# A change to a kernel

A Trainium2 kernel in raw Bass. Each change is traced through the code before it is run; then its result is given, and at the end why.

## The inputs

The reference program's inputs, by name, type and shape:

~~~text
x: float32 [8, 1024, 128]
adj: int32 [1024, 1024]
L0_gnn_Wq: float32 [128, 128]
L0_gnn_bq: float32 [128]
L0_gnn_Wk: float32 [128, 128]
L0_gnn_bk: float32 [128]
L0_gnn_Wv: float32 [128, 128]
L0_gnn_bv: float32 [128]
L0_gnn_Wo: float32 [128, 128]
L0_gnn_bo: float32 [128]
L0_gnn_gamma: float32 [128]
L0_gnn_beta: float32 [128]
L1_gnn_wq: float32 [128, 128]
L1_gnn_bq: float32 [128]
L1_gnn_wk: float32 [128, 128]
L1_gnn_bk: float32 [128]
L1_gnn_wv: float32 [128, 128]
L1_gnn_bv: float32 [128]
L1_gnn_wo: float32 [128, 128]
L1_gnn_bo: float32 [128]
~~~

## The kernel

This version passes the check below.

~~~python
from collections import namedtuple
from contextlib import ExitStack
import concourse.bass as bass
from concourse import mybir
F32 = mybir.dt.float32
F32R = mybir.dt.float32r
BF16 = mybir.dt.bfloat16
I8 = mybir.dt.int8
I32 = mybir.dt.int32
ALU = mybir.AluOpType
ACT = mybir.ActivationFunctionType
AX_X = mybir.AxisListType.X
P = 128
HEADS = 4
HD = P // HEADS
RING = 8
STAGE = 4
CLIP = 10.0
MASKED = -1e30
EPS = 1e-5
UNITS = 32
PAIRS = 16
DMA = 16
STACK_DMAS = 16
Batch = namedtuple("Batch", "layer par g b turn first at")
def uses_of(batch, prev, nxt):
    order = []
    if prev is not None:
        order += (["R1"] if prev.layer else []) + ["Wo1"]
    if nxt is not None:
        order += ["X0", "X1", "Q0", "Q1", "K0", "K1"]
    if batch is not None and batch.layer:
        order += ["R0"]
    if nxt is not None:
        order += ["V0", "V1"]
    if batch is not None:
        order += ["Wo0"]
    return order
def wait(eng, sem, n):
    if isinstance(n, int) and n <= 0:
        return
    eng.wait_ge(sem, n)
def wait_alone(eng, sem, n, passed):
    wait(eng, sem, n)
    if not isinstance(n, int):
        eng.sem_inc(passed, 1)
def adj_block_kernel(
    nc, x, adj, wq0, bq0, wk0, bk0, wv0, bv0, wo0, bo0, gamma, beta,
    wq1, bq1, wk1, bk1, wv1, bv1, wo1, bo1, out, x1_dram,
):
    B, N, F = x.shape
    T = N // P
    assert F == P and T == 8 and B == 8
    SCALE = float(HD) ** -0.5
    HALF = N // 2
    x_view = x.rearrange("b (t p) f -> b p t f", p=P)
    x1_view = x1_dram.rearrange("b (t p) f -> b p t f", p=P)
    out_view = out.rearrange("b (t p) f -> b p t f", p=P)
    def one(view, b):
        return view[bass.ds(b, 1)].rearrange("o p t f -> (o p) t f")
    with ExitStack() as ctx:
        def sb(name, shape, dt=F32):
            return ctx.enter_context(nc.sbuf_tensor(name, shape, dt))
        def sem(name):
            return ctx.enter_context(nc.semaphore(name))
        clip_mask = sb("clip_mask", [P, T, N], I8)
        bias_mask = sb("bias_mask", [P, T, N], BF16)
        q_stack = [sb(f"q_stack{i}", [P, HEADS, N], F32R) for i in range(2)]
        k_stack = [sb(f"k_stack{i}", [P, HEADS, N], F32R) for i in range(2)]
        v_tok = [sb(f"v_tok{i}", [P, T, P]) for i in range(2)]
        stage = sb("stage", [P, STAGE, N])
        ring = sb("ring", [P, RING, N])
        x_in = sb("x_in", [P, T, P])
        x_t = sb("x_t", [P, N])
        hi = {"Q": sb("q_hi", [P, N], F32R), "K": sb("k_hi", [P, N], F32R)}
        lo = {"Q": sb("q_lo", [P, N], F32R), "K": sb("k_lo", [P, N], F32R)}
        x_res = sb("x_res", [P, T, P])
        x_bo = sb("x_bo", [P, T, P])
        y = [sb(f"y{i}", [P, T, P]) for i in range(2)]
        b_rows = y[1][0:1, :, :].rearrange("p t f -> p (t f)")
        norm_row = sb("norm_row", [P, 2, HALF])
        scaled = sb("scaled", [P, 2, HALF])
        ctx_t = sb("ctx_t", [P, 2, HALF])
        w_t = sb("w_t", [P, 2, 4, P])
        b_cols = sb("b_cols", [P, 4])
        b_all = sb("b_all", [P, 6, P])
        ident = sb("ident", [P, P])
        ident_bf = sb("ident_bf", [P, P], BF16)
        ones = sb("ones", [P, P])
        row_max = sb("row_max", [P, 2, UNITS])
        row_sum = sb("row_sum", [P, 2, UNITS])
        inv_sum = sb("inv_sum", [P, 16])
        stats = sb("stats", [P, T, 6])
        moments = sb("moments", [P, T, 2])
        rstd = sb("rstd", [P, T])
        power = sb("power", [P, T])
        score = ctx.enter_context(nc.psum_tensor("score", [P, 2, N], F32))
        acc = ctx.enter_context(nc.psum_tensor("acc", [P, 3, HALF], F32))
        work = ctx.enter_context(nc.psum_tensor("work", [P, HALF], F32))
        consts_made = sem("consts_made")
        weights_loaded = sem("weights_loaded")
        rows_loaded = sem("rows_loaded")
        adj_loaded = [sem(f"adj_loaded{i}") for i in range(4)]
        weights_turned = sem("weights_turned")
        weights_placed = sem("weights_placed")
        bias_scaled = sem("bias_scaled")
        mask_biased = sem("mask_biased")
        mask_turned = sem("mask_turned")
        mask_clipped = sem("mask_clipped")
        xin_loaded = sem("xin_loaded")
        xres_loaded = sem("xres_loaded")
        q_stacked = sem("q_stacked")
        k_stacked = sem("k_stacked")
        first_k_stacked = sem("first_k_stacked")
        stored = [sem(f"stored{i}") for i in range(2)]
        work_ready = sem("work_ready")
        work_read = sem("work_read")
        hi_ready = sem("hi_ready")
        xbo_ready = sem("xbo_ready")
        l0_scores = sem("l0_scores")
        l0_clipped = sem("l0_clipped")
        l0_exped = sem("l0_exped")
        l0_sums = sem("l0_sums")
        l0_ctx = sem("l0_ctx")
        l0_lned = sem("l0_lned")
        l0_inv = sem("l0_inv")
        l0_scaled = sem("l0_scaled")
        l0_summed = sem("l0_summed")
        l1_scores = sem("l1_scores")
        l1_masked = sem("l1_masked")
        l1_exped = sem("l1_exped")
        l1_turned = sem("l1_turned")
        l1_copied0 = sem("l1_copied0")
        l1_copied1 = sem("l1_copied1")
        l1_ctx = sem("l1_ctx")
        l1_recip = sem("l1_recip")
        l1_inv = sem("l1_inv")
        l1_expanded = sem("l1_expanded")
        l1_normed = sem("l1_normed")
        stats_made = sem("stats_made")
        moments_made = sem("moments_made")
        ln_steps = sem("ln_steps")
        waits_passed = {e: sem(f"waits_passed_{e}") for e in ("sp", "dve", "pool")}
        def ln_base(m):
            return 1 + (11 * m.b if m.layer == 0 else 11 * B + 4 * m.b)
        def moments_base(m):
            return 2 * m.b if m.layer == 0 else 2 * B + m.b
        def use(m, prev, nxt, name):
            return m.at + uses_of(m, prev, nxt).index(name) + 1
        def on_dve(u):
            return u % 4 != 3
        def stack(eng, passed, m, which, first_use):
            dst = (q_stack if which == "Q" else k_stack)[m.par]
            done = q_stacked if which == "Q" else k_stacked if eng is nc.sync else first_k_stacked
            slots = (hi, hi, lo, lo) if which == "Q" else (hi, lo, hi, lo)
            wait_alone(eng, work_read, first_use + 1, passed)
            if m.layer == 0:
                wait_alone(eng, l0_scores, UNITS * (m.b - 1), passed)
            else:
                wait_alone(eng, l0_scores, UNITS * B - UNITS * (1 if m.first else 0), passed)
                wait_alone(eng, l1_scores, UNITS * (m.b - 1), passed)
            for j, part in enumerate(slots):
                for h in range(HEADS):
                    eng.dma_start(dst[HD * j:HD * j + HD, h, :].bitcast(F32),
                                 part[which][HD * h:HD * h + HD, :].bitcast(F32)).then_inc(done, DMA)
        def wait_stacked(eng, which, m, batches):
            if which == "Q":
                wait(eng, q_stacked, DMA * STACK_DMAS * (m.g + batches))
            elif isinstance(m.g, int) and m.g + batches <= 1:
                wait(eng, first_k_stacked, DMA * STACK_DMAS * (m.g + batches))
            else:
                wait(eng, k_stacked, DMA * STACK_DMAS * (m.g + batches - 1))
        def walk(eng, body, prologue, epilogue):
            at0 = 8
            def batch(layer, par, b, turn):
                if layer == 0:
                    at = at0 if isinstance(b, int) and b == 0 else at0 - 1 + 10 * b
                else:
                    at = at0 - 1 + 10 * B if isinstance(b, int) and b == 0 else at0 - 2 + 10 * B + 12 * b
                return Batch(layer, par, b + B * layer, b, turn, isinstance(b, int) and b == 0, at)
            prologue(batch(0, 0, 0, 0))
            for layer in range(2):
                before = batch(0, 1, B - 1, B // 2 - 1) if layer else None
                body(batch(layer, 0, 0, 0), before, batch(layer, 1, 1, 0))
                with eng.Fori(0, (B - 2) // 2) as i:
                    odd, even = batch(layer, 1, 2 * i + 1, i), batch(layer, 0, 2 * i + 2, i + 1)
                    body(odd, batch(layer, 0, 2 * i, i), even)
                    body(even, odd, batch(layer, 1, 2 * i + 3, i + 1))
                last = batch(layer, 1, B - 1, B // 2 - 1)
                body(last, batch(layer, 0, B - 2, B // 2 - 1), batch(1, 0, 0, 0) if layer == 0 else None)
            epilogue(last)
        def setup_bank(i):
            return work[:, :] if i % 4 == 3 else acc[:, i % 4, :]
        def last_at():
            return 8 - 2 + 10 * B + 12 * (B - 1) + 4
        TAIL = range(UNITS, UNITS + 7)
        def at_once(m):
            return m.layer == 1 and m.first
        block = ctx.enter_context(nc.Block())
        @block.sync
        def _(sp):
            for half in stored:
                sp.sem_inc(half, DMA)
            w_in = x_t[:, :].rearrange("p (l m f) -> p l m f", l=2, m=4)
            for i, w in enumerate((wq0, wk0, wv0, wo0, wq1, wk1, wv1, wo1)):
                sp.dma_start(w_in[:, i // 4, i % 4, :], w).then_inc(weights_loaded, DMA)
            sp.dma_start(x_in[:, :, :], x_view[0]).then_inc(xin_loaded, DMA)
            adj_view = adj.rearrange("(t p) k -> p t k", p=P)
            adj_in = ring[:, :, :].bitcast(I32)
            for i, loaded in enumerate(adj_loaded):
                sp.dma_start(adj_in[:, 2 * i:2 * i + 2, :], adj_view[:, 2 * i:2 * i + 2, :]).then_inc(loaded, DMA)
            def store(m):
                target = x1_view if m.layer == 0 else out_view
                wait_alone(sp, ln_steps, ln_base(m) + (11 if m.layer == 0 else 4), waits_passed["sp"])
                sp.dma_start(one(target, m.b), y[m.par][:, :, :]).then_inc(stored[m.par], DMA)
            def body(m, prev, nxt):
                if nxt is not None:
                    wait_alone(sp, hi_ready, 4 * m.g + 4, waits_passed["sp"])
                    if nxt.layer == 1:
                        wait_alone(sp, stored[nxt.par], DMA * (nxt.turn + 2), waits_passed["sp"])
                    source = x_view if nxt.layer == 0 else x1_view
                    sp.dma_start(x_in[:, :, :], one(source, nxt.b)).then_inc(xin_loaded, DMA)
                    stack(sp, waits_passed["sp"], nxt, "Q", use(m, prev, nxt, "Q0"))
                    stack(sp, waits_passed["sp"], nxt, "K", use(m, prev, nxt, "K0"))
                if prev is not None:
                    store(prev)
            def prologue(m):
                stack(sp, waits_passed["sp"], m, "Q", 3)
            def epilogue(m):
                store(m)
                for half in stored:
                    sp.wait_ge(half, DMA * (B + 1))
            walk(sp, body, prologue, epilogue)
        @block.tensor
        def _(pe):
            def fill(n):
                wait(pe, work_read, n - 1)
            def turn_tile(out, tile):
                return pe.transpose(out, tile, ident[:, :])
            def turn_weights(layer):
                for m in range(4):
                    mm = turn_tile(score[:, 0, layer * HALF + m * P:layer * HALF + (m + 1) * P],
                                   x_t[:, (layer * 4 + m) * P:(layer * 4 + m + 1) * P])
                mm.then_inc(weights_turned, 1)
            def spread_rows():
                pe.wait_ge(rows_loaded, DMA * 10)
                for i, (a, b) in enumerate(((0, 4), (4, 6))):
                    pe.matmul(score[:, 1, i * HALF:i * HALF + (b - a) * P], ones[0:1, :], b_rows[0:1, a * P:b * P],
                              start=True, stop=True).then_inc(weights_turned, 1)
            def prep(m, name, n, bank=work[:, :]):
                half = int(name[1])
                cols = slice(half * HALF, (half + 1) * HALF)
                if m.layer == 0 and m.first:
                    wait(pe, work_read, n - 4)
                else:
                    fill(n)
                if name[0] == "X":
                    if half == 0:
                        pe.wait_ge(xin_loaded, DMA * (m.g + 1))
                    for t in range(4):
                        mm = turn_tile(bank[:, t * P:(t + 1) * P], x_in[:, 4 * half + t, :])
                elif name[0] == "V":
                    for t in range(4):
                        mm = pe.matmul(bank[:, t * P:(t + 1) * P], x_t[:, (4 * half + t) * P:(4 * half + t + 1) * P],
                                       w_t[:, m.layer, 2, :], start=True, stop=True)
                else:
                    mm = pe.matmul(bank, w_t[:, m.layer, "QK".index(name[0]), :], x_t[:, cols],
                                   start=True, stop=True)
                mm.then_inc(work_ready, 1)
            def project(m, half, n):
                fill(n)
                if m.layer == 0:
                    pe.wait_ge(l0_summed, 14 * m.b + 7 * (half + 1))
                else:
                    pe.wait_ge(l1_normed, 2 * m.b + half + 1)
                for t in range(4):
                    mm = pe.matmul(work[:, t * P:(t + 1) * P], ctx_t[:, half, t * P:(t + 1) * P],
                                   w_t[:, m.layer, 3, :], start=True, stop=True)
                mm.then_inc(work_ready, 1)
            def turn_inverse(m, half, n):
                fill(n)
                pe.wait_ge(l1_expanded, 2 * m.b + half + 1)
                for t in range(4):
                    mm = turn_tile(work[:, t * P:(t + 1) * P], norm_row[:, 0, t * P:(t + 1) * P])
                mm.then_inc(work_ready, 1)
            def scores(m, u):
                if u == 0:
                    wait_stacked(pe, "Q", m, 1)
                    wait_stacked(pe, "K", m, 1)
                    if m.layer == 0 and m.first:
                        pe.wait_ge(mask_clipped, T)
                    if m.layer == 1 and m.first:
                        pe.wait_ge(l0_clipped, UNITS * B)
                qs, ks = q_stack[m.par], k_stack[m.par]
                if m.layer == 0:
                    wait(pe, l0_clipped, UNITS * m.b + u - 1)
                    half, kt, hp = u // 16, u // 2 % 8, u % 2
                    for i in range(2):
                        h = 2 * hp + i
                        mm = pe.matmul(score[:, u % 2, i * HALF:(i + 1) * HALF], ks[:, h, kt * P:(kt + 1) * P],
                                       qs[:, h, half * HALF:(half + 1) * HALF], start=True, stop=True)
                    mm.then_inc(l0_scores, 1)
                else:
                    wait(pe, l1_masked, UNITS * m.b + u - 1)
                    qt, h = u // 4, u % 4
                    for i in range(2):
                        mm = pe.matmul(score[:, u % 2, i * HALF:(i + 1) * HALF], qs[:, h, qt * P:(qt + 1) * P],
                                       ks[:, h, i * HALF:(i + 1) * HALF], start=True, stop=True)
                    mm.then_inc(l1_scores, 1)
            def pair(m, p):
                pe.wait_ge(l0_exped, UNITS * m.b + 2 * p + 2)
                for what in range(2):
                    if (what == 0) == (p == 0):
                        wait(pe, l0_lned, PAIRS * m.b + p)
                    else:
                        wait(pe, l0_scaled, PAIRS * m.b + (p - 1 if p else 0))
                    bank = (2 * p + what) % 3
                    for h in range(HEADS):
                        u = 2 * p + h // 2
                        w = v_tok[m.par][:, p % 8, HD * h:HD * h + HD] if what else ones[:, 0:HD]
                        mm = pe.matmul(acc[HD * h:HD * h + HD, bank, :], w,
                                       ring[:, u % RING, (h % 2) * HALF:(h % 2 + 1) * HALF],
                                       start=True, stop=True)
                    mm.then_inc(l0_ctx if what else l0_sums, 1)
            def turn(m, u):
                pe.wait_ge(l1_exped, UNITS * m.b + u + 1)
                if m.first and u == 0:
                    pe.wait_ge(l0_lned, PAIRS * B)
                    pe.wait_ge(l0_scaled, PAIRS * B)
                for c in range(2):
                    wait(pe, (l1_copied0, l1_copied1)[c], UNITS * m.b + u)
                    for t in range(4):
                        mm = turn_tile(acc[:, c, t * P:(t + 1) * P],
                                       stage[:, u % STAGE, (4 * c + t) * P:(4 * c + t + 1) * P])
                    mm.then_inc(l1_turned, 1)
            def context(m, qt, part):
                if part == 0:
                    pe.wait_ge(l1_copied0, UNITS * m.b + 4 * qt + 4)
                    pe.wait_ge(l1_copied1, UNITS * m.b + 4 * qt + 4)
                    if qt % 4 == 0:
                        wait(pe, l1_normed, 2 * m.b + qt // 4)
                for kt in ((0, 1, 2), (3, 4, 5), (6, 7))[part]:
                    for h in range(HEADS):
                        mm = pe.matmul(acc[HD * h:HD * h + HD, 2, (qt % 4) * P:(qt % 4 + 1) * P],
                                       v_tok[m.par][:, kt, HD * h:HD * h + HD],
                                       ring[:, (4 * qt + h) % RING, kt * P:(kt + 1) * P],
                                       start=(kt == 0), stop=(kt == T - 1))
                if part == 2:
                    mm.then_inc(l1_ctx, 1)
            def attend(m, s):
                if m.layer == 0:
                    if s % 2 and 5 <= s <= 35:
                        pair(m, (s - 5) // 2)
                else:
                    if 3 <= s < UNITS + 3:
                        turn(m, s - 3)
                    if 7 <= s < UNITS + 6 and (s - 7) % 4 < 3:
                        context(m, (s - 7) // 4, (s - 7) % 4)
            PREP_AT = {10: "X0", 11: "X1", 12: "Q0", 14: "Q1", 16: "K0", 18: "K1", 22: "V0", 24: "V1"}
            def body(m, prev, nxt):
                if at_once(m):
                    for s in TAIL:
                        attend(prev, s)
                for s in range(UNITS):
                    scores(m, s)
                    if prev is not None:
                        if not at_once(m):
                            attend(prev, s + UNITS)
                        if prev.layer and s == 5:
                            turn_inverse(prev, 1, use(m, prev, nxt, "R1"))
                        if s == 8:
                            project(prev, 1, use(m, prev, nxt, "Wo1"))
                    attend(m, s)
                    if nxt is not None and s in PREP_AT:
                        prep(nxt, PREP_AT[s], use(m, prev, nxt, PREP_AT[s]))
                    if m.layer and s == 20:
                        turn_inverse(m, 0, use(m, prev, nxt, "R0"))
                    if s == 27:
                        project(m, 0, use(m, prev, nxt, "Wo0"))
            def prologue(m):
                pe.wait_ge(consts_made, 5)
                pe.wait_ge(weights_loaded, DMA * 8)
                turn_weights(0)
                turn_weights(1)
                for i, name in enumerate(("X0", "X1", "Q0", "Q1", "K0", "K1", "V0", "V1")):
                    if name == "Q0":
                        pe.wait_ge(weights_placed, 1)
                        pe.wait_ge(work_read, 2)
                    prep(m, name, i + 1, setup_bank(i))
                spread_rows()
                score_bf = score[:, :, :].bitcast(BF16).rearrange("p a (c n) -> p (a c) n", c=2)
                pe.wait_ge(mask_biased, T)
                pe.wait_ge(weights_placed, 4)
                for kt in range(T):
                    wait(pe, mask_clipped, kt - 3)
                    for qt in range(T):
                        mm = pe.transpose(score_bf[:, kt % 4, qt * P:(qt + 1) * P],
                                          bias_mask[:, qt, kt * P:(kt + 1) * P], ident_bf[:, :])
                    mm.then_inc(mask_turned, 1)
            def epilogue(m):
                for s in range(UNITS, UNITS + 6):
                    attend(m, s)
                turn_inverse(m, 1, last_at() + 1)
                project(m, 1, last_at() + 2)
            walk(pe, body, prologue, epilogue)
        @block.vector
        def _(dve):
            def place_weights(layer):
                dve.wait_ge(weights_turned, layer + 1)
                turned = score[:, 0, layer * HALF:(layer + 1) * HALF]
                dve.tensor_scalar(w_t[:, layer, 0, :], turned[:, 0:P], SCALE, None, ALU.mult)
                dve.tensor_copy(w_t[:, layer, 1:4, :],
                                turned[:, P:4 * P].rearrange("p (m f) -> p m f", m=3)).then_inc(weights_placed, 1)
            def place_rows():
                for i, (a, b) in enumerate(((0, 4), (4, 6))):
                    dve.wait_ge(weights_turned, 3 + i)
                    dve.tensor_copy(b_all[:, a:b, :],
                                    score[:, 1, i * HALF:i * HALF + (b - a) * P].rearrange("p (m f) -> p m f", f=P))\
                       .then_inc(weights_placed, 1)
            adj_in = ring[:, :, :].bitcast(I32)
            score_bf = score[:, :, :].bitcast(BF16).rearrange("p a (c n) -> p (a c) n", c=2)
            def bias_masks():
                for t in range(T):
                    if t % 2 == 0:
                        dve.wait_ge(adj_loaded[t // 2], DMA)
                    dve.tensor_scalar(bias_mask[:, t, :], adj_in[:, t, :], 0.0, MASKED, ALU.is_equal, ALU.mult)\
                       .then_inc(mask_biased, 1)
            def clip_masks():
                for kt in range(T):
                    dve.wait_ge(mask_turned, kt + 1)
                    dve.tensor_scalar(clip_mask[:, kt, :], score_bf[:, kt % 4, :], -2 * CLIP, CLIP,
                                      ALU.max, ALU.add).then_inc(mask_clipped, 1)
            def low_part(m, name, n, bank=work[:, :]):
                which, half = name[0], int(name[1])
                cols = slice(half * HALF, (half + 1) * HALF)
                k = ("Q0", "Q1", "K0", "K1").index(name)
                dve.wait_ge(hi_ready, 4 * m.g + k + 1)
                c = 2 * m.layer + "QK".index(which)
                dve.scalar_tensor_tensor(out=lo[which][:, cols], in0=bank, scalar=b_cols[:, c:c + 1],
                                         in1=hi[which][:, cols].bitcast(F32), op0=ALU.add, op1=ALU.subtract)\
                   .then_inc(work_read, 1)
            def take_v(m, half, n, bank=work[:, :]):
                dve.wait_ge(work_ready, n)
                if m.layer == 0:
                    wait(dve, l0_ctx, PAIRS * (m.b - 1))
                else:
                    dve.wait_ge(l0_ctx, PAIRS * B - PAIRS * (1 if m.first else 0))
                    wait(dve, l1_ctx, T * (m.b - 1))
                dve.tensor_tensor(v_tok[m.par][:, 4 * half:4 * half + 4, :],
                                  bank.rearrange("p (t f) -> p t f", t=4),
                                  b_all[:, 2 + m.layer, :][:, None, :].to_broadcast([P, 4, P]), ALU.add)\
                   .then_inc(work_read, 1)
            def clip(m, u):
                dve.wait_ge(l0_scores, UNITS * m.b + u + 1)
                wait(dve, l0_exped, UNITS * m.b + u - STAGE + 1)
                half, kt = u // 16, u // 2 % 8
                dve.scalar_tensor_tensor(
                    out=stage[:, u % STAGE, :].rearrange("p (h n) -> p h n", h=2),
                    in0=score[:, u % 2, :].rearrange("p (h n) -> p h n", h=2), scalar=-CLIP,
                    in1=clip_mask[:, kt, half * HALF:(half + 1) * HALF][:, None, :].to_broadcast([P, 2, HALF]),
                    op0=ALU.max, op1=ALU.min).then_inc(l0_clipped, 1)
            def scale_pair(m, p):
                dve.wait_ge(l0_ctx, PAIRS * m.b + p + 1)
                dve.wait_ge(l0_inv, PAIRS * m.b + p + 1)
                half, kt = p // 8, p % 8
                if kt == 0:
                    target = ctx_t[:, half, :]
                else:
                    target = scaled[:, p % 2, :]
                    adds = 7 * half + kt - 1
                    wait(dve, l0_summed, 14 * m.b + adds - (1 if kt > 1 else 0))
                dve.tensor_tensor(target, acc[:, (2 * p + 1) % 3, :], norm_row[:, p % 2, :], ALU.mult)\
                   .then_inc(l0_scaled, 1)
            def mask_max(m, u):
                dve.wait_ge(l1_scores, UNITS * m.b + u + 1)
                wait_alone(dve, l1_turned, 2 * (UNITS * m.b + u - STAGE + 1), waits_passed["dve"])
                if m.first and u == 0:
                    dve.wait_ge(l0_exped, UNITS * B)
                dve.tensor_tensor_reduce(
                    out=stage[:, u % STAGE, :], in0=score[:, u % 2, :], in1=bias_mask[:, u // 4, :],
                    scale=-1.0, scalar=3e38, op0=ALU.add, op1=ALU.min,
                    accum_out=row_max[:, m.par, u:u + 1]).then_inc(l1_masked, 1)
            def copy_turned(m, u):
                dve.wait_ge(l1_turned, 2 * (UNITS * m.b + u + 1))
                wait(dve, l1_ctx, T * m.b + u // 4 - 1)
                dve.tensor_copy(ring[:, u % RING, HALF:N], acc[:, 1, :]).then_inc(l1_copied1, 1)
            def invert(m, half):
                dve.wait_ge(l1_exped, UNITS * m.b + 16 * (half + 1))
                wait(dve, l1_expanded, 2 * m.b + half)
                units = slice(16 * half, 16 * half + 16)
                dve.reciprocal(inv_sum[:, :], row_sum[:, m.par, units]).then_inc(l1_recip, 1)
                dve.wait_ge(l1_recip, 4 * m.b + 2 * half + 1)
                dve.scalar_tensor_tensor(out=inv_sum[:, :], in0=row_max[:, m.par, units], scalar=-0.5 * MASKED,
                                         in1=inv_sum[:, :], op0=ALU.is_lt, op1=ALU.mult).then_inc(l1_recip, 1)
            def normalise(m, half, n):
                dve.wait_ge(l1_ctx, T * m.b + 4 * (half + 1))
                dve.wait_ge(work_read, n)
                dve.tensor_tensor(ctx_t[:, half, :], acc[:, 2, :], norm_row[:, 1, :], ALU.mult).then_inc(l1_normed, 1)
            def add_residual(m, half, n):
                dve.wait_ge(work_ready, n)
                if half == 0:
                    dve.wait_ge(xbo_ready, m.g + 1)
                    wait(dve, stored[m.par], DMA * (m.turn + B // 2 * m.layer + 1))
                dve.tensor_tensor(y[m.par][:, 4 * half:4 * half + 4, :],
                                  work[:, :].rearrange("p (t f) -> p t f", t=4),
                                  x_bo[:, 4 * half:4 * half + 4, :], ALU.add).then_inc(work_read, 1)
            def layer_stats(m, which, n, part):
                if which == 0 and part == 0:
                    dve.wait_ge(work_read, n)
                    wait(dve, ln_steps, ln_base(m))
                elif part == 0:
                    dve.wait_ge(ln_steps, ln_base(m) + 7)
                for t in (2 * part, 2 * part + 1):
                    dve.bn_stats(stats[:, t, :], y[m.par][:, t, :]).then_inc(stats_made, 1)
                if part == 3:
                    wait_alone(dve, stats_made, T * (moments_base(m) + which + 1), waits_passed["dve"])
                    for t in range(T):
                        mm = dve.bn_aggr(moments[:, t, :], stats[:, t, :])
                    mm.then_inc(moments_made, 1)
            def attend(m, s, n_r=(None, None)):
                if m.layer == 0:
                    if s % 2 == 0 and 6 <= s <= 36:
                        scale_pair(m, (s - 6) // 2)
                else:
                    if 2 <= s < UNITS + 2 and on_dve(s - 2):
                        copy_turned(m, s - 2)
            LOW_AT = {12: "Q0", 14: "Q1", 16: "K0", 18: "K1"}
            V_AT = {22: 0, 24: 1}
            def body(m, prev, nxt):
                if at_once(m):
                    for s in TAIL:
                        attend(prev, s)
                for s in range(UNITS):
                    (mask_max if m.layer else clip)(m, s)
                    if prev is not None:
                        if not at_once(m):
                            attend(prev, s + UNITS)
                        if prev.layer and s == 1:
                            invert(prev, 1)
                        if prev.layer and s == 5:
                            normalise(prev, 1, use(m, prev, nxt, "R1"))
                        if s == 8:
                            add_residual(prev, 1, use(m, prev, nxt, "Wo1"))
                        if 9 <= s < 13:
                            layer_stats(prev, 0, use(m, prev, nxt, "Wo1"), s - 9)
                        if prev.layer == 0 and 22 <= s < 26:
                            layer_stats(prev, 1, None, s - 22)
                    if nxt is not None:
                        if s in LOW_AT:
                            low_part(nxt, LOW_AT[s], use(m, prev, nxt, LOW_AT[s]))
                        if s in V_AT:
                            take_v(nxt, V_AT[s], use(m, prev, nxt, f"V{V_AT[s]}"))
                    if m.layer and s == 17:
                        invert(m, 0)
                    if m.layer and s == 21:
                        normalise(m, 0, use(m, prev, nxt, "R0"))
                    if s == 27:
                        add_residual(m, 0, use(m, prev, nxt, "Wo0"))
                    attend(m, s)
            def prologue(m):
                place_weights(0)
                dve.wait_ge(rows_loaded, DMA * 10)
                dve.tensor_scalar(b_cols[:, 0:4:2], b_cols[:, 0:4:2], SCALE, None, ALU.mult).then_inc(bias_scaled, 1)
                place_weights(1)
                for i, name in enumerate(("Q0", "Q1", "K0", "K1")):
                    low_part(m, name, 3 + i, setup_bank(2 + i))
                place_rows()
                dve.wait_ge(weights_placed, 4)
                for half in range(2):
                    take_v(m, half, 7 + half, setup_bank(6 + half))
                bias_masks()
                clip_masks()
            def epilogue(m):
                for s in range(UNITS, UNITS + 2):
                    attend(m, s)
                invert(m, 1)
                normalise(m, 1, last_at() + 1)
                add_residual(m, 1, last_at() + 2)
                for part in range(4):
                    layer_stats(m, 0, last_at() + 2, part)
            walk(dve, body, prologue, epilogue)
        @block.scalar
        def _(act):
            for i, v in enumerate((bq0, bk0, bq1, bk1)):
                act.dma_start(b_cols[:, i:i + 1], v.rearrange("(d a) -> d a", a=1)).then_inc(rows_loaded, DMA)
            for i, v in enumerate((bo0, bo1, bv0, bv1, gamma, beta)):
                act.dma_start(b_rows[0:1, i * P:(i + 1) * P], v.rearrange("(a d) -> a d", a=1)).then_inc(rows_loaded, DMA)
            act.preload_act_table_set("natural_log_exp_and_others")
            def take_x(half, n, bank=work[:, :]):
                act.wait_ge(work_ready, n)
                act.activation(x_t[:, half * HALF:(half + 1) * HALF], bank, ACT.Copy).then_inc(work_read, 1)
            def high_part(m, name, n, bank=work[:, :]):
                which, half = name[0], int(name[1])
                act.wait_ge(work_ready, n)
                wait_stacked(act, which, m, 0)
                c = 2 * m.layer + "QK".index(which)
                act.activation(hi[which][:, half * HALF:(half + 1) * HALF], bank, ACT.Identity,
                               bias=b_cols[:, c:c + 1]).then_inc(hi_ready, 1)
            def exp0(m, u):
                act.wait_ge(l0_clipped, UNITS * m.b + u + 1)
                wait(act, l0_ctx, PAIRS * m.b + u // 2 - 3)
                act.activation(ring[:, u % RING, :], stage[:, u % STAGE, :], ACT.Exp).then_inc(l0_exped, 1)
            def log_sums(m, p):
                act.wait_ge(l0_sums, PAIRS * m.b + p + 1)
                wait(act, l0_scaled, PAIRS * m.b + p - 1)
                act.activation(norm_row[:, p % 2, :], acc[:, (2 * p) % 3, :], ACT.Ln).then_inc(l0_lned, 1)
            def inverse_sums(m, p):
                act.wait_ge(l0_lned, PAIRS * m.b + p + 1)
                act.activation(norm_row[:, p % 2, :], norm_row[:, p % 2, :], ACT.Exp, scale=-1.0).then_inc(l0_inv, 1)
            def exp1(m, u):
                act.wait_ge(l1_masked, UNITS * m.b + u + 1)
                act.activation(stage[:, u % STAGE, :], stage[:, u % STAGE, :], ACT.Exp,
                               bias=row_max[:, m.par, u:u + 1], scale=-1.0,
                               accum_out=row_sum[:, m.par, u:u + 1]).then_inc(l1_exped, 1)
            def copy_turned(m, u, c):
                act.wait_ge(l1_turned, 2 * (UNITS * m.b + u) + c + 1)
                wait(act, l1_ctx, T * m.b + u // 4 - 1)
                act.activation(ring[:, u % RING, c * HALF:(c + 1) * HALF], acc[:, c, :], ACT.Copy)\
                   .then_inc((l1_copied0, l1_copied1)[c], 1)
            def take_inverse(m, half, n):
                act.wait_ge(work_ready, n)
                wait(act, l1_normed, 2 * m.b + half)
                act.activation(norm_row[:, 1, :], work[:, :], ACT.Copy).then_inc(work_read, 1)
            def attend(m, s):
                if m.layer == 1 and 1 <= s < UNITS + 1:
                    copy_turned(m, s - 1, 0)
                    if not on_dve(s - 1):
                        copy_turned(m, s - 1, 1)
            def pair_before(m, s):
                if m is not None and m.layer == 0 and s % 2 == 0 and 4 <= s <= 34:
                    log_sums(m, (s - 4) // 2)
            def pair_after(m, s):
                if m is not None and m.layer == 0 and s % 2 == 0 and 4 <= s <= 34:
                    inverse_sums(m, (s - 4) // 2)
            def body(m, prev, nxt):
                if at_once(m):
                    for s in TAIL:
                        pair_before(prev, s)
                        pair_after(prev, s)
                for s in range(UNITS):
                    if not at_once(m):
                        pair_before(prev, s + UNITS)
                    pair_before(m, s)
                    if prev is not None and prev.layer and s == 4:
                        take_inverse(prev, 1, use(m, prev, nxt, "R1"))
                    if nxt is not None:
                        if s in (9, 10):
                            take_x(s - 9, use(m, prev, nxt, f"X{s - 9}"))
                        if s in (11, 13, 15, 17):
                            name = {11: "Q0", 13: "Q1", 15: "K0", 17: "K1"}[s]
                            high_part(nxt, name, use(m, prev, nxt, name))
                    if m.layer and s == 19:
                        take_inverse(m, 0, use(m, prev, nxt, "R0"))
                    (exp1 if m.layer else exp0)(m, s)
                    if not at_once(m):
                        pair_after(prev, s + UNITS)
                    pair_after(m, s)
                    if prev is not None:
                        attend(prev, s + UNITS)
                    attend(m, s)
            def prologue(m):
                act.wait_ge(weights_turned, 2)
                for half in range(2):
                    take_x(half, 1 + half, setup_bank(half))
                act.wait_ge(bias_scaled, 1)
                for i, name in enumerate(("Q0", "Q1", "K0", "K1")):
                    high_part(m, name, 3 + i, setup_bank(2 + i))
                act.wait_ge(mask_biased, T)
            def epilogue(m):
                attend(m, UNITS)
                take_inverse(m, 1, last_at() + 1)
            walk(act, body, prologue, epilogue)
        @block.gpsimd
        def _(pool):
            pool.memset(ident[:, :], 0.0).then_inc(consts_made, 1)
            pool.memset(ones[:, :], 1.0).then_inc(consts_made, 1)
            pool.memset(power[:, :], -0.5).then_inc(consts_made, 1)
            pool.wait_ge(consts_made, 3)
            pool.affine_select(out=ident[:, :], in_=ident[:, :], compare_op=ALU.not_equal, fill=1.0, base=0,
                               pattern=[[-1, P]], channel_multiplier=1).then_inc(consts_made, 1)
            pool.wait_ge(consts_made, 4)
            pool.tensor_copy(ident_bf[:, :], ident[:, :]).then_inc(consts_made, 1)
            pool.sem_inc(ln_steps, 1)
            def spread(row):
                return row[:, None, :].to_broadcast([P, T, P])
            def per_token(col):
                return col[:, :, None].to_broadcast([P, T, P])
            def load_residual(m, prev):
                if m.layer == 1:
                    wait_alone(pool, stored[m.par], DMA * (m.turn + 2), waits_passed["pool"])
                source = x_view if m.layer == 0 else x1_view
                if prev is not None:
                    wait_alone(pool, xbo_ready, m.g, waits_passed["pool"])
                    if prev.layer == 0:
                        wait_alone(pool, ln_steps, ln_base(prev) + 7, waits_passed["pool"])
                pool.dma_start(x_res[:, :, :], one(source, m.b)).then_inc(xres_loaded, DMA)
            def add_bias(m, prev, n_free):
                pool.wait_ge(xres_loaded, DMA * (m.g + 1))
                if prev is not None:
                    pool.wait_ge(work_read, n_free)
                else:
                    pool.wait_ge(weights_placed, 3)
                pool.tensor_tensor(x_bo[:, :, :], x_res[:, :, :], spread(b_all[:, m.layer, :]), ALU.add)\
                    .then_inc(xbo_ready, 1)
            def step(op, m, k):
                if k > 1:
                    wait_alone(pool, ln_steps, ln_base(m) + k - 1, waits_passed["pool"])
                op().then_inc(ln_steps, 1)
            def normalise_tokens(m, k):
                which, k0 = (0, 0) if k < 8 else (1, 7)
                if k == k0 + 1:
                    wait_alone(pool, moments_made, moments_base(m) + which + 1, waits_passed["pool"])
                yt = y[m.par][:, :, :]
                if k == k0 + 1:
                    step(lambda: pool.tensor_scalar(rstd[:, :], moments[:, :, 1], EPS, 1.0, ALU.add, ALU.mult), m, k)
                elif k == k0 + 2:
                    step(lambda: pool.tensor_tensor(rstd[:, :], rstd[:, :], power[:, :], ALU.pow), m, k)
                elif k == k0 + 3:
                    step(lambda: pool.tensor_tensor(yt, yt, per_token(moments[:, :, 0]), ALU.subtract), m, k)
                elif k == k0 + 4:
                    step(lambda: pool.tensor_tensor(yt, yt, per_token(rstd[:, :]), ALU.mult), m, k)
            def affine_residual(m, k):
                yt = y[m.par][:, :, :]
                other = {5: spread(b_all[:, 4, :]), 6: spread(b_all[:, 5, :]), 7: x_res[:, :, :]}[k]
                step(lambda: pool.tensor_tensor(yt, yt, other, ALU.mult if k == 5 else ALU.add), m, k)
            def sum_pair(m, p):
                half, kt = p // 8, p % 8
                pool.wait_ge(l0_scaled, PAIRS * m.b + p + 1)
                if kt:
                    wait(pool, l0_summed, 14 * m.b + 7 * half + kt - 1)
                    pool.tensor_tensor(ctx_t[:, half, :], ctx_t[:, half, :], scaled[:, p % 2, :], ALU.add)\
                        .then_inc(l0_summed, 1)
            def expand(m, half, n_free):
                pool.wait_ge(l1_recip, 4 * m.b + 2 * half + 2)
                if m.first and half == 0:
                    pool.wait_ge(l0_scaled, PAIRS * B)
                elif n_free is not None:
                    pool.wait_ge(work_ready, n_free)
                pool.tensor_tensor(norm_row[:, 0, :].rearrange("p (u d) -> p u d", d=HD),
                                   inv_sum[:, :, None].to_broadcast([P, 16, HD]),
                                   ones[:, 0:1][:, :, None].to_broadcast([P, 16, HD]), ALU.mult).then_inc(l1_expanded, 1)
            def attend(m, s):
                if m.layer == 0 and s % 2 == 0 and 8 <= s <= 38:
                    sum_pair(m, (s - 8) // 2)
            LN_AT = ({13: (1, 2, 3), 15: (4,), 17: (5,), 19: (6,), 21: (7,), 27: (8, 9, 10), 29: (11,)},
                     {13: (1, 2, 3), 15: (4,)})
            def body(m, prev, nxt):
                if at_once(m):
                    for s in TAIL:
                        attend(prev, s)
                for s in range(UNITS):
                    if prev is not None:
                        if not at_once(m):
                            attend(prev, s + UNITS)
                        if prev.layer and s == 2:
                            expand(prev, 1, prev.at + uses_of(prev, prev, m).index("R0") + 1 - (1 if prev.first else 0))
                    attend(m, s)
                    if prev is not None:
                        for k in LN_AT[prev.layer].get(s, ()):
                            (affine_residual if 5 <= k <= 7 else normalise_tokens)(prev, k)
                    if s == 22:
                        load_residual(m, prev)
                    if m.layer and s == 18:
                        expand(m, 0, use(m, prev, nxt, "R1") if prev.layer else None)
                    if s == 25:
                        add_bias(m, prev, use(m, prev, nxt, "Wo1") if prev is not None else None)
            def prologue(m):
                stack(pool, waits_passed["pool"], m, "K", 5)
            def epilogue(m):
                expand(m, 1, m.at + 3)
                for k in range(1, 5):
                    normalise_tokens(m, k)
            walk(pool, body, prologue, epilogue)
_INS = ["x", "adj"] + [f"L0_gnn_{n}" for n in ("Wq", "bq", "Wk", "bk", "Wv", "bv", "Wo", "bo", "gamma", "beta")] \
    + [f"L1_gnn_{n}" for n in ("wq", "bq", "wk", "bk", "wv", "bv", "wo", "bo")]
def kernel(**inputs):
    import numpy as _np
    import concourse.bacc as _bacc
    from concourse import mybir as _mybir
    from concourse.bass_utils import run_bass_kernel_spmd as _run
    nc = _bacc.Bacc("TRN2", target_bir_lowering=False, num_devices=1)
    arrays, args = {}, []
    for name in _INS:
        a = _np.ascontiguousarray(inputs[name])
        arrays[f"in_{name}"] = a
        args.append(nc.dram_tensor(f"in_{name}", a.shape, _mybir.dt.from_np(a.dtype), kind="ExternalInput").ap())
    shape = tuple(inputs["x"].shape)
    out = nc.dram_tensor("out_0", shape, _mybir.dt.float32, kind="ExternalOutput").ap()
    x1 = nc.dram_tensor("x1_scratch", shape, _mybir.dt.float32, kind="Internal").ap()
    adj_block_kernel(nc, *args, out, x1)
    r = _run(nc, [arrays], core_ids=[0])
    return r.results[0]["out_0"]
~~~

## The check

Each version is built for the chip and then run in the instruction-level simulator with its race detector on. The run must end, and the outputs must be finite and agree with the reference within bounds. A version can fail by a data race, a semaphore race, a deadlock, NaN or inf, wrong values, a read of memory that it has not written, or a refusal by the build. The simulator fills memory that was never written with NaN and refuses most reads of bytes that still belong to an earlier tile.

## Change 1, to the kernel above

~~~diff
--- before.py
+++ after.py
@@ -82,7 +82,7 @@
         scaled = sb("scaled", [P, 2, HALF])
         ctx_t = sb("ctx_t", [P, 2, HALF])
         w_t = sb("w_t", [P, 2, 4, P])
-        b_cols = sb("b_cols", [P, 4])
+        b_cols = sb("b_cols", [P, 5])
         b_all = sb("b_all", [P, 6, P])
         ident = sb("ident", [P, P])
         ident_bf = sb("ident_bf", [P, P], BF16)
@@ -170,6 +170,22 @@
                 wait(eng, first_k_stacked, DMA * STACK_DMAS * (m.g + batches))
             else:
                 wait(eng, k_stacked, DMA * STACK_DMAS * (m.g + batches - 1))
+        def take_v(eng, m, half, n, bank):
+            eng.wait_ge(work_ready, n)
+            if m.layer == 0:
+                wait(eng, l0_ctx, PAIRS * (m.b - 1))
+            else:
+                eng.wait_ge(l0_ctx, PAIRS * B - PAIRS * (1 if m.first else 0))
+                wait(eng, l1_ctx, T * (m.b - 1))
+            target = v_tok[m.par][:, 4 * half:4 * half + 4, :]
+            values = bank.rearrange("p (t f) -> p t f", t=4)
+            if eng is nc.scalar:
+                eng.activation(target, values, ACT.Copy).then_inc(work_read, 1)
+            elif m.layer == 0:
+                eng.tensor_copy(target, values).then_inc(work_read, 1)
+            else:
+                eng.tensor_tensor(target, values, b_all[:, 3, :][:, None, :].to_broadcast([P, 4, P]), ALU.add)\
+                   .then_inc(work_read, 1)
         def walk(eng, body, prologue, epilogue):
             at0 = 8
             def batch(layer, par, b, turn):
@@ -227,9 +243,12 @@
             def prologue(m):
                 stack(sp, waits_passed["sp"], m, "Q", 3)
             def epilogue(m):
-                store(m)
-                for half in stored:
-                    sp.wait_ge(half, DMA * (B + 1))
+                for half in range(2):
+                    sp.wait_ge(ln_steps, ln_base(m) + 3 + half)
+                    sp.dma_start(out_view[m.b, :, 4 * half:4 * half + 4, :],
+                                 y[m.par][:, 4 * half:4 * half + 4, :]).then_inc(stored[m.par], DMA)
+                sp.wait_ge(stored[0], DMA * (B + 1))
+                sp.wait_ge(stored[1], DMA * (B + 2))
             walk(sp, body, prologue, epilogue)
         @block.tensor
         def _(pe):
@@ -243,10 +262,13 @@
                                    x_t[:, (layer * 4 + m) * P:(layer * 4 + m + 1) * P])
                 mm.then_inc(weights_turned, 1)
             def spread_rows():
-                pe.wait_ge(rows_loaded, DMA * 10)
+                pe.wait_ge(rows_loaded, DMA * 11)
                 for i, (a, b) in enumerate(((0, 4), (4, 6))):
                     pe.matmul(score[:, 1, i * HALF:i * HALF + (b - a) * P], ones[0:1, :], b_rows[0:1, a * P:b * P],
                               start=True, stop=True).then_inc(weights_turned, 1)
+                pe.wait_ge(bias_scaled, 2)
+                pe.matmul(score[:, 0, 0:P], b_cols[:, 4:5].to_broadcast([P, P]), w_t[:, 0, 3, :],
+                          start=True, stop=True).then_inc(weights_turned, 1)
             def prep(m, name, n, bank=work[:, :]):
                 half = int(name[1])
                 cols = slice(half * HALF, (half + 1) * HALF)
@@ -390,7 +412,7 @@
                 spread_rows()
                 score_bf = score[:, :, :].bitcast(BF16).rearrange("p a (c n) -> p (a c) n", c=2)
                 pe.wait_ge(mask_biased, T)
-                pe.wait_ge(weights_placed, 4)
+                pe.wait_ge(weights_placed, 5)
                 for kt in range(T):
                     wait(pe, mask_clipped, kt - 3)
                     for qt in range(T):
@@ -398,9 +420,10 @@
                                           bias_mask[:, qt, kt * P:(kt + 1) * P], ident_bf[:, :])
                     mm.then_inc(mask_turned, 1)
             def epilogue(m):
-                for s in range(UNITS, UNITS + 6):
+                for s in range(UNITS, UNITS + 5):
                     attend(m, s)
                 turn_inverse(m, 1, last_at() + 1)
+                attend(m, UNITS + 5)
                 project(m, 1, last_at() + 2)
             walk(pe, body, prologue, epilogue)
         @block.vector
@@ -417,6 +440,10 @@
                     dve.tensor_copy(b_all[:, a:b, :],
                                     score[:, 1, i * HALF:i * HALF + (b - a) * P].rearrange("p (m f) -> p m f", f=P))\
                        .then_inc(weights_placed, 1)
+                dve.wait_ge(weights_turned, 5)
+                dve.wait_ge(weights_placed, 4)
+                dve.tensor_tensor(b_all[:, 0, :], score[:, 0, 0:P], b_all[:, 0, :], ALU.add)\
+                   .then_inc(weights_placed, 1)
             adj_in = ring[:, :, :].bitcast(I32)
             score_bf = score[:, :, :].bitcast(BF16).rearrange("p a (c n) -> p (a c) n", c=2)
             def bias_masks():
@@ -438,17 +465,6 @@
                 c = 2 * m.layer + "QK".index(which)
                 dve.scalar_tensor_tensor(out=lo[which][:, cols], in0=bank, scalar=b_cols[:, c:c + 1],
                                          in1=hi[which][:, cols].bitcast(F32), op0=ALU.add, op1=ALU.subtract)\
-                   .then_inc(work_read, 1)
-            def take_v(m, half, n, bank=work[:, :]):
-                dve.wait_ge(work_ready, n)
-                if m.layer == 0:
-                    wait(dve, l0_ctx, PAIRS * (m.b - 1))
-                else:
-                    dve.wait_ge(l0_ctx, PAIRS * B - PAIRS * (1 if m.first else 0))
-                    wait(dve, l1_ctx, T * (m.b - 1))
-                dve.tensor_tensor(v_tok[m.par][:, 4 * half:4 * half + 4, :],
-                                  bank.rearrange("p (t f) -> p t f", t=4),
-                                  b_all[:, 2 + m.layer, :][:, None, :].to_broadcast([P, 4, P]), ALU.add)\
                    .then_inc(work_read, 1)
             def clip(m, u):
                 dve.wait_ge(l0_scores, UNITS * m.b + u + 1)
@@ -548,8 +564,8 @@
                     if nxt is not None:
                         if s in LOW_AT:
                             low_part(nxt, LOW_AT[s], use(m, prev, nxt, LOW_AT[s]))
-                        if s in V_AT:
-                            take_v(nxt, V_AT[s], use(m, prev, nxt, f"V{V_AT[s]}"))
+                        if s in V_AT and nxt.layer == 1:
+                            take_v(dve, nxt, V_AT[s], use(m, prev, nxt, f"V{V_AT[s]}"), work[:, :])
                     if m.layer and s == 17:
                         invert(m, 0)
                     if m.layer and s == 21:
@@ -559,15 +575,15 @@
                     attend(m, s)
             def prologue(m):
                 place_weights(0)
-                dve.wait_ge(rows_loaded, DMA * 10)
+                dve.wait_ge(rows_loaded, DMA * 11)
                 dve.tensor_scalar(b_cols[:, 0:4:2], b_cols[:, 0:4:2], SCALE, None, ALU.mult).then_inc(bias_scaled, 1)
+                dve.tensor_scalar(b_cols[:, 4:5], b_cols[:, 4:5], float(T), None, ALU.mult).then_inc(bias_scaled, 1)
                 place_weights(1)
                 for i, name in enumerate(("Q0", "Q1", "K0", "K1")):
                     low_part(m, name, 3 + i, setup_bank(2 + i))
                 place_rows()
-                dve.wait_ge(weights_placed, 4)
                 for half in range(2):
-                    take_v(m, half, 7 + half, setup_bank(6 + half))
+                    take_v(dve, m, half, 7 + half, setup_bank(6 + half))
                 bias_masks()
                 clip_masks()
             def epilogue(m):
@@ -578,10 +594,16 @@
                 add_residual(m, 1, last_at() + 2)
                 for part in range(4):
                     layer_stats(m, 0, last_at() + 2, part)
+                dve.wait_ge(ln_steps, ln_base(m) + 2)
+                for t in range(T):
+                    mm = dve.tensor_scalar(y[m.par][:, t, :], y[m.par][:, t, :], moments[:, t, 0:1], rstd[:, t:t + 1],
+                                           ALU.subtract, ALU.mult)
+                    if t % 4 == 3:
+                        mm.then_inc(ln_steps, 1)
             walk(dve, body, prologue, epilogue)
         @block.scalar
         def _(act):
-            for i, v in enumerate((bq0, bk0, bq1, bk1)):
+            for i, v in enumerate((bq0, bk0, bq1, bk1, bv0)):
                 act.dma_start(b_cols[:, i:i + 1], v.rearrange("(d a) -> d a", a=1)).then_inc(rows_loaded, DMA)
             for i, v in enumerate((bo0, bo1, bv0, bv1, gamma, beta)):
                 act.dma_start(b_rows[0:1, i * P:(i + 1) * P], v.rearrange("(a d) -> a d", a=1)).then_inc(rows_loaded, DMA)
@@ -649,6 +671,9 @@
                         if s in (11, 13, 15, 17):
                             name = {11: "Q0", 13: "Q1", 15: "K0", 17: "K1"}[s]
                             high_part(nxt, name, use(m, prev, nxt, name))
+                        if s in (21, 23) and nxt.layer == 0:
+                            half = (s - 21) // 2
+                            take_v(act, nxt, half, use(m, prev, nxt, f"V{half}"), work[:, :])
                     if m.layer and s == 19:
                         take_inverse(m, 0, use(m, prev, nxt, "R0"))
                     (exp1 if m.layer else exp0)(m, s)
@@ -768,7 +793,7 @@
                 stack(pool, waits_passed["pool"], m, "K", 5)
             def epilogue(m):
                 expand(m, 1, m.at + 3)
-                for k in range(1, 5):
+                for k in (1, 2):
                     normalise_tokens(m, k)
             walk(pool, body, prologue, epilogue)
 _INS = ["x", "adj"] + [f"L0_gnn_{n}" for n in ("Wq", "bq", "Wk", "bk", "Wv", "bv", "Wo", "bo", "gamma", "beta")] \
~~~

### Trace

1. Hunks in order.
 - `b_cols` grows from 4 to 5 columns (SBUF).
 - A shared `take_v(eng, ...)` gets three branches: ACT copy, DVE copy, DVE add. It touches `work_ready`, `work_read`, `l0_ctx`, `l1_ctx` and `v_tok`.
 - The SP epilogue stores the last batch as two halves, on `ln_steps` and `stored`.
 - `spread_rows` waits for 11 row loads and gains a matmul into `score[:, 0, 0:P]`, `weights_turned` 5.
 - The PE waits for `weights_placed` 5. The PE epilogue moves `turn_inverse` before the last context part.
 - `place_rows` adds into `b_all[:, 0, :]`. The old `take_v` goes.
 - The DVE body takes V only for layer 1. The DVE prologue scales column 4 and drops a wait. The DVE epilogue does the last normalisation.
 - ACT loads `bv0` and takes V of layer 0 at s = 21 and 23. The Pool epilogue keeps only k = 1, 2.

2. Space: `b_cols` goes from 16 to 20 bytes. The sum is 204800 for everything up to and including `w_t`, then 20 + 3072 + 512 + 256 + 512 + 256 + 256 + 64 + 192 + 64 + 32 + 32 = 5268, giving 210068. The usable size is about 212992, so even padding to 32 fits.

3. Is the bias algebra right? In layer 0 each pair p has its own sum over 128 keys of one kt (`ones[:, 0:HD]`) and its own inverse, and eight kt are added. The weights of one query therefore total 8 = T. A bias bv0 adds 8·bv0 to the context, and after projection 8·bv0 times `w_t[:, 0, 3, :]`. The matmul uses lhsT = column 4 broadcast to [128,128] and rhs = `w_t[:, 0, 3, :]`, so every row gets that vector. Column 4 was scaled by `float(T)`. `b_all` row 0 is bo0, and layer 0 residuals add `b_all[:, 0, :]`. The values agree up to rounding.

4. Row loads: ACT issues 5 column DMAs and 6 row DMAs, 11 × 16 = 176. Both waits now say `DMA * 11`, the full total, as these row loads need, which share one DMA semaphore with no wait between them.

5. `bias_scaled`: the first increment follows the scaling of columns 0 and 2, the second that of column 4. ACT waits for 1, met by the first on an in-order engine. The PE waits for 2 before reading column 4. ACT reads of columns 0 and 1 are disjoint from column 4.

6. Does the new matmul overwrite turned weights still being read? `score[:, 0, 0:P]` is bank 0, read by `place_weights(0)`. The PE passed `weights_placed` 1 at Q0 and then `bias_scaled` 2, both later on the DVE. `place_weights(1)` reads bank 1, another bank. `w_t[:, 0, 3, :]` is covered by the same `weights_placed` 1. The stationary operand is fp32 with a zero free step and dim 0 on partitions; the Trainium skill states no rule against that step.

7. `weights_turned` counts 2, 4, then 5. The DVE waits for 5 and for its own `weights_placed` 4, which settles the read-after-write of `b_all[:, 0, :]`. One input is PSUM and one SBUF, so that is legal. The mask transposes into bank 0 follow `pe.wait_ge(weights_placed, 5)`.
 Deadlock? The PE reaches `spread_rows` after V1, which needs `work_read` 4. Those come from two ACT and two DVE reads before `place_rows`. `bias_scaled` 2 is earlier still. It flows.

8. Pool's first `add_bias` waits only `weights_placed` 3, while row 0 is final at 5. Is it a race? `add_bias` is at s = 25 of batch 0. Before it, at s = 8, Pool's `sum_pair` waits `l0_scaled` 1. That comes from a DVE multiply which waits `l0_ctx` 1 from the PE, and the PE issued it only after `weights_placed` 5. The chain orders write before read.

9. The DVE prologue `take_v` no longer reads `b_all`, so the dropped wait guarded nothing there. In layer 1 row 3 is read, written at `weights_placed` 4, which `place_rows` still awaits. `work_read` becomes 7 and 8 as before.

10. ACT `take_v`: `eng is nc.scalar` uses the same identity test form as `eng is nc.sync` in `stack`. An ACT copy from PSUM [128,4,128] to fp32 SBUF is legal. Copy appears in every table set.
 Ordering of `v_tok`: first trip m.b = 0, nxt.b = 1, `l0_ctx` wait is 0; `v_tok[1]` is fresh. With nxt.b = 2 it waits 16, so all reads of `v_tok[0]` by batch 0 are done. With nxt.b = 7 it waits 96, batches 0 to 5, covering batch 5. PE readers in the next batch come after `project(m, 0)`, whose `fill` demands `work_read` of V1. Layer 1's DVE writes wait `l0_ctx` too.

11. Can ACT hang at s = 21, since the PE prepares V0 at s = 22? `scores(22)` needs clips 0 to 20; clip 20 needs 17 exps, and ACT has issued 21. The PE's pair 8 at s = 21 needs `l0_exped` 18, `l0_scaled` 8 − 1 = 7 and `l0_lned` 8, where log_sums(7) was at ACT s = 18. `fill` needs K1's read, DVE s = 18. All are behind ACT s = 21.
 At ACT s = 23 the PE must reach s = 24: pair 9 needs 20 exps and `l0_lned` 9 (ACT s = 20); clip 22 needs 19 exps. ACT's log_sums(9) at s = 22 waits for pair 9's sums, which need `l0_exped` 20. No cycle.
 In the loop, `work_read` increments alternate engines but each is serialised by `fill`.

12. PE epilogue: s = 35, 36, 37 are parts 0, 1, 2 of qt = 7. `turn_inverse` now sits before part 2 and waits `l1_expanded` 16. Does that depend on part 2? Pool's `expand` needs `l1_recip`. The DVE `invert` needs all `l1_exped` and comes after copy_turned(30), which waits `l1_ctx` 62, done at qt = 5. Neither needs the last context. `last_at()` = 174, and m.at = 170 with four uses agrees. The transpose writes the `work` bank, while the open accumulation is in `acc` bank 2, so its bits stay. `normalise` still waits `l1_ctx` 64 and `work_read` 175.

13. DVE epilogue: `ln_base` of batch 7 is 1 + 88 + 28 = 117. Pool's k = 1, 2 give 119, and the DVE waits 119. `rstd` is complete then, and `moments` is ordered through `moments_made` and Pool. Both pointer scalars are fp32 [P,1]; (y − mean)·rstd is the old pair of steps. Increments after t = 3 and t = 7 give 120 and 121, and SP waits for 120 and 121. The first DMA reads tiles 0 to 3 while the DVE writes 4 to 7, disjoint bytes.

14. `stored[1]`: 1 + 4 + 3 + 2 = 10 = B + 2; `stored[0]`: 1 + 4 + 4 = 9. The final waits are full totals, with no waiter at an intermediate value after the split. `m.b` is the integer 7, so `out_view[m.b, ...]` is a plain slice matching [128,4,128].

15. Weighing: no fault was found. The riskiest new access is the late rewrite of `b_all[:, 0, :]` against Pool's `weights_placed` 3 wait, closed by `pe.wait_ge(weights_placed, 5)` and the `l0_scaled` wait in `sum_pair`. The second risk is ACT's V copy in the loop, closed by step 11. The forecast is a pass.

Verdict before the run: it passes the check (chance of passing: 88 in 100).

### Result

The version passed the check.

## Why change 1 passed

A near version failed with a data race:

~~~text
PsumBankConflict: PSUM bank conflict (core 0): DVE READ(score) and the earlier PE WRITE(score) both use PSUM bank 3, partitions 0-31, and nothing orders them: the earlier instruction is PE instruction #31 and engine DVE is only synchronized with PE instructions through #30.
Prior Instruction I-577 :  PE Matmult wait:S[bias_scaled]>=2 out=[dt.float32@score_set+1920:[[2048, 128], [1, 128]]] in=[dt.float32@w_t_set+384:[[1024, 128], [1, 128]], dt.float32@b_cols_set+4:[[5, 128], [0, 128]]] start_tensor_calc=True stop_tensor_calc=True tile_size=(128, 128) tile_position=(0, 0)  update:S[weights_turned]++1
[cut]
~~~

From that version to this one (the hunks that bear on the fault; 4 others are left out):

~~~diff
--- before.py
+++ after.py
@@ -265,5 +268,5 @@
                               start=True, stop=True).then_inc(weights_turned, 1)
                 pe.wait_ge(bias_scaled, 2)
-                pe.matmul(score[:, 1, N - P:N], b_cols[:, 4:5].to_broadcast([P, P]), w_t[:, 0, 3, :],
+                pe.matmul(score[:, 0, 0:P], b_cols[:, 4:5].to_broadcast([P, P]), w_t[:, 0, 3, :],
                           start=True, stop=True).then_inc(weights_turned, 1)
             def prep(m, name, n, bank=work[:, :]):
@@ -439,5 +443,5 @@
                 dve.wait_ge(weights_turned, 5)
                 dve.wait_ge(weights_placed, 4)
-                dve.tensor_tensor(b_all[:, 0, :], score[:, 1, N - P:N], b_all[:, 0, :], ALU.add)\
+                dve.tensor_tensor(b_all[:, 0, :], score[:, 0, 0:P], b_all[:, 0, :], ALU.add)\
                    .then_inc(weights_placed, 1)
             adj_in = ring[:, :, :].bitcast(I32)
~~~

The most breakable place is the PSUM bank chosen for the added bias matmul. In the near version it wrote `score[:, 1, N - P:N]`. The message prints `score_set+1920`, which is bank 3 at 512 fp32 per bank. The second copy of `place_rows` reads `score[:, 1, HALF:HALF+2*P]`, also bank 3, after `weights_turned` 4 only. The PE issues the new matmul behind `bias_scaled` 2, which says nothing about that copy. The message says DVE is synchronised through PE #30 while the write is #31. It cuts the DVE instruction, so that copy is the likely reader. The columns differ, but the PSUM page's rule goes by bank and quadrant, not by address.

Here the matmul writes `score[:, 0, 0:P]`, bank 0. Its previous readers are the two instructions of `place_weights(0)`. They end with `weights_placed` 1, which the PE awaited at `"Q0"`, and `bias_scaled` 2 comes later still on the DVE. The DVE reads bank 0 again only after `weights_turned` 5, and `pe.wait_ge(weights_placed, 5)` holds the mask transposes back until that read is done. The copies in `place_rows` touch banks 2 and 3 only, so they may run beside the matmul.

On a chip. No chip run of this version is shown, and a pass in the simulator leaves that open.

The trace in hindsight. The forecast was right. Step 6 decided it: bank 0 has no reader left when the added matmul is issued. One step is false. Step 9 says "row 3 is read, written at `weights_placed` 4"; row 3 lies in the first copy, `(0, 4)`, which raises `weights_placed` to 3. The second copy, rows 4 and 5, raises it to 4. The conclusion stands, since the DVE awaits 4 in `place_rows`. Step 15 ranks Pool's read of row 0 as the main risk, though the near run shows that the bank choice was the tighter one. The pass settles, in the simulator, the doubts about the stationary operand's zero step and the moved `turn_inverse`. No step rested on left-out lines.

To carry over. When a matmul is added into a PSUM tensor already in use, list every other engine's access to that bank and quadrant, reads and writes, not just to those columns, and find what orders each against the matmul, such as a wait on the PE after an earlier access or a wait for the matmul before a later one.
